# A change to a kernel

A Trainium2 kernel in raw Bass. Each change is traced through the code before it is run; then its result is given, and at the end why.

## The inputs

From the reference program:

~~~python
kernel_name = 'mk_perceiver_d1_seqx_r2_4b3488'
~~~

The reference program's inputs, by name, type and shape:

~~~text
x: float32 [32, 64, 512]
ctx_1024: float32 [32, 1601, 512]
L0_xattn_w_sim: float32 [1536]
L0_xattn_b_sim: float32 [1]
L0_xattn_W_qv: float32 [2048, 512]
L0_xattn_b_qv: float32 [512]
L0_attn_Wq: float32 [512, 512]
L0_attn_bq: float32 [512]
L0_attn_Wk: float32 [512, 512]
L0_attn_bk: float32 [512]
L0_attn_Wv: float32 [512, 512]
L0_attn_bv: float32 [512]
L0_attn_Wm: float32 [512, 512]
L0_attn_bm: float32 [512]
L0_ffn_w_router: float32 [8, 512]
L0_ffn_w1_stack: float32 [8, 512, 512]
L0_ffn_w2_stack: float32 [8, 512, 512]
L0_ffn_ws1: float32 [1024, 512]
L0_ffn_ws2: float32 [512, 1024]
~~~

## The kernel

This version passes the check below. Parts that the changes do not touch are left out, as marked.

~~~python
from contextlib import ExitStack
import concourse.bass as bass
from concourse import mybir
F32 = mybir.dt.float32
I32 = mybir.dt.int32
U32 = mybir.dt.uint32
F32R = mybir.dt.float32r
ALU = mybir.AluOpType
ACT = mybir.ActivationFunctionType
AX = mybir.AxisListType.X
P = 128
B, S, D = 32, 64, 512
J = 1601
T = B * S // P
KD = D // P
# ... lines 16 to 24 left out
FS = 1024
KF = FS // P
E, F = 8, 512
GT = (2 * B * S) // P + E - 1
# ... lines 29 to 34 stand in the diff
EPS = 1e-5
SCALE = float(HD) ** 0.5
MASKED = -1.0e12
BIG = 3.0e38
def perceiver_layer(nc, x, ctx_n, ctx_t, w1, w23, b_sim, w_qv, b_qv, wq, wk, wv, wm, b_qk, bv, bm,
# ... lines 40 to 43 left out
    with ExitStack() as stack:
        def sb(name, shape, dt=F32):
            return stack.enter_context(nc.sbuf_tensor(name, shape, dt))
        def sem(name):
            return stack.enter_context(nc.semaphore(name))
# ... lines 49 to 54 left out
        row_a = sb("row_a", [P, D])
        row_b = sb("row_b", [P, D])
        w23c = sb("w23c", [P, 2, KD])
        bqkc = sb("bqkc", [P, 2, KD])
        bsim = sb("bsim", [P, 1])
# ... lines 60 to 78 left out
        ARENA = 42528
        SPLIT = 21 * KD * P * 2
        with nc.sbuf_tensor("arena", [P, ARENA + T * D], F32) as arena:
            pass
        with nc.sbuf_tensor("raw_weights", [P, 4, KD, D], F32) as raw_weights:
# ... lines 84 to 87 left out
        with nc.sbuf_tensor("raw_ws2", [P, KF, D], F32) as raw_ws2:
            pass
        split_ws2 = sb("split_ws2", [P, 2, KF, D], F32R)
        sb("arena_rest", [P, ARENA + T * D - WS - 2 * KF * D])
        X = arena[:, ARENA:].rearrange("p (t d) -> p t d", d=D)
        used = [0]
        def at(lo):
            used[0] = lo
# ... lines 96 to 114 left out
        w_qv_sb = carve(4 * KD, D)
# ... lines 116 to 118 left out
        hc = carve(D)
        hc2 = carve(D)
# ... lines 121 to 152 left out
        ws2_sb = carve(KF, D)
        ws2_p = split_ws2[:, 1], split_ws2[:, 0]
# ... lines 155 to 157 left out
        raw_ws1 = raw_weights[:, 0:2].rearrange("p a k d -> p (a k d)").rearrange("p (k n) -> p k n", n=FS)
        ws1_lo = as_split(carve(KD, FS))
        at(4 * KD * D + 2 * D)
        ws1_hi = as_split(carve(KD, FS))
        ws1_p = ws1_hi, ws1_lo
        shT_p = [as_split(carve(KF, 2 * P)) for _ in range(2)]
        h2T_p = [as_split(carve(KD, 2 * P)) for _ in range(2)]
        relu = [row_a[:, :], row_b[:, :]]
# ... lines 166 to 194 left out
        inter = row_a[:, :]
        h2_l = row_b[:, :]
        h2T_l = [xgT, interT]
        shT_l = [arena[:, lo:lo + KF * P].rearrange("p (k n) -> p k n", n=P)
                 for lo in (6 * KD * D, 6 * KD * D + 3 * D)]
        assert KF * P == 2 * D
# ... lines 201 to 207 left out
        def group_bank(p, g):
            return bank(5 if isinstance(p, int) and p == 0 and g == 2 else 1 + g)
# ... lines 210 to 216 stand in the diff
        rows_in = sem("rows_in")
        w1_in, w2_in, wr_in = (sem(n) for n in ("w1_in", "w2_in", "wr_in"))
        pool_step, consts_ready = sem("pool_step"), sem("consts_ready")
        pool_go = sem("pool_go")
        dve_step = sem("dve_step")
        stats_ready = sem("stats_ready")
        var_ready, std_ready, ln_ready = sem("var_ready"), sem("std_ready"), sem("ln_ready")
        hc_ready, c_ready, hc2_ready, xb_ready = (
            sem(n) for n in ("hc_ready", "c_ready", "hc2_ready", "xb_ready"))
# ... lines 226 to 253 left out
        ws1_split, ws2_split, wsl_in = sem("ws1_split"), sem("ws2_split"), sem("wsl_in")
        ws1_in, ws2_in = sem("ws1_in"), sem("ws2_in")
# ... lines 256 to 269 left out
        x_v = x.rearrange("(t p) d -> p t d", p=P)
        out_v = out.rearrange("(t p) d -> p t d", p=P)
        block = stack.enter_context(nc.Block())
# ... lines 273 to 283 stand in the diff
                        src = ctx_t[bass.ds(2 * t + h, 1), k].rearrange("o p n -> p (o n)")
                        sp.dma_start(ctxT[h][:, k, :], src).then_inc(ctxT_in[k], 16)
            def load_ctx_N(t, first):
                for q in range(NP):
                    if not first:
                        sp.wait_ge(pv_done, NP * t + (q + 1 - NP))
                    for h in range(2):
                        one = ctx_n[bass.ds(2 * t + h, 1)].rearrange("o j d -> (o j) d")
                        if q < NP - 1:
                            n = JM // (NP - 1)
                            main = one[0:JM * P].rearrange("(p c) d -> p c d", c=JM)
                            sp.dma_start(ctxN[h][:, n * q:n * (q + 1), :],
# ... lines 296 to 307 stand in the diff
                    sp.dma_start(X[:, TX:TY, :], x_v[:, TX:TY, :]).then_inc(x_in[0], 16)
# ... lines 309 to 314 stand in the diff
            sp.wait_ge(sim_done, KD * (T))
            for dst, src in zip(w_raw, (wq, wk, wv, wm)):
                sp.dma_start(dst, src.rearrange("(k p) n -> p k n", p=P)).then_inc(attnw_in, 16)
            sp.wait_ge(c_ready, T)
            sp.dma_start(row_a[:, :], bv.partition_broadcast(P)).then_inc(rows_in, 16)
            sp.wait_ge(xb_ready, T)
            sp.dma_start(row_b[:, :], bm.partition_broadcast(P)).then_inc(rows_in, 16)
            sp.wait_ge(feats_done, T)
            sp.dma_start(raw_ws2[:, :, :], ws2t.rearrange("(k p) n -> p k n", p=P)).then_inc(ws2_in, 16)
# ... lines 324 to 331 left out
            sp.dma_start(raw_ws1, ws1t.rearrange("(k p) n -> p k n", p=P)).then_inc(ws1_in, 16)
# ... lines 333 to 337 left out
            for i in range(2):
                r = slice(TH // 2 * i, TH // 2 * (i + 1))
                sp.wait_ge(x3_ready, TH // 2 * (i + 1))
                sp.dma_start(away[:, r, :], X[:, r, :]).then_inc(x3_out[i], 16)
# ... lines 342 to 371 left out
            for lo, hi, dst, src in ((1, 1 + KD, ws1_sb, ws1t), (1 + KD, 1 + KD + KF, ws2_sb, ws2t)):
                with sp.Fori(lo, hi) as n:
                    for i in range(2):
                        slots(2 * n + i, i)
                    k = bass.ds(n - lo, 1)
                    sp.dma_start(dst[:, k, :], src.rearrange("(k p) n -> p k n", p=P)[:, k, :]).then_inc(wsl_in, 16)
            with sp.Fori(1 + KD + KF, GP - 1) as n:
# ... lines 379 to 383 left out
            sp.dma_start(X[:, 0:TH, :], x3_away.rearrange("(t p) d -> p t d", p=P)).then_inc(x3_back, 16)
            with sp.Fori(0, T - 2) as t:
                sp.wait_ge(mix_ready, t + 1)
                sp.dma_start(out_v[:, bass.ds(t, 1), :], X[:, bass.ds(t, 1), :]).then_inc(out_sem, 16)
            for t in (T - 2, T - 1):
                sp.wait_ge(mix_ready, t + 1)
                sp.wait_ge(x3_ready, t + 1)
                sp.dma_start(out_v[:, t:t + 1, :], X[:, t:t + 1, :]).then_inc(out_sem, 16)
            sp.wait_ge(out_sem, 16 * T)
        @block.gpsimd
        def _(pool):
# ... lines 395 to 407 left out
                                    base=-S, pattern=[[-1, S]], channel_multiplier=1).then_inc(consts_ready, 1)
            def copies(t, first):
# ... lines 410 to 419 stand in the diff
            pool.wait_ge(pv_done, NP * (T))
            for i in range(2):
                nc.gpsimd.memset(Kbd[i], 0.0).then_inc(kbd_zero, 1)
            pool.wait_ge(feats_done, T)
# ... lines 424 to 445 stand in the diff
            nc.gpsimd.iota(iota_k, pattern=[[P, T]], base=0, channel_multiplier=0,
# ... lines 447 to 449 left out
            with pool.Fori(0, T // 2) as n:
                for i in range(2):
# ... lines 452 to 454 left out
                    pool.sem_inc(pool_go, 1)
# ... lines 456 to 461 left out
            def gather(n, i, first):
                if not first:
                    pool.wait_ge(mix_ready, 4 * (n - 1) + i + 1)
                    pool.sem_inc(pool_go, 1)
# ... lines 466 to 468 left out
                pool.sem_inc(pool_go, 1)
# ... lines 470 to 475 left out
            with pool.Fori(1, T // 4) as n:
# ... lines 477 to 479 left out
        def _(act):
            def copy(o, i):
                return nc.scalar.activation(o, i, ACT.Copy)
            def sqrt_of_var(s, lo=0, hi=T):
                act.wait_ge(var_ready, s + 1)
                nc.scalar.activation(var[:, lo:hi], var[:, lo:hi], ACT.Sqrt).then_inc(std_ready, 1)
# ... lines 486 to 492 left out
            def normed_copy(t, i, first=False):
                act.wait_ge(qT_ready, KD * (t + 1))
                if not first:
                    act.wait_ge(feats_done, t - 1)
                copy(F1[i].rearrange("p a b -> p (a b)"), bank(4)).then_inc(F1_ready, 1)
            def after_scores(t, i, first=False, more=True):
                for g in (0, 2):
                    act.wait_ge(et_done, 4 * t + g + 1)
# ... lines 501 to 508 stand in the diff
                for h in range(2):
                    r = slice(S * h, S * (h + 1))
                    nc.scalar.activation(bexp[r, :],
# ... lines 512 to 517 stand in the diff
                act.wait_ge(hqT_done, t + 1)
                copy(F2.rearrange("p a b -> p (a b)"), bank(5)).then_inc(F2_ready, 1)
            def stage_a(t, i, more=True):
                attended_copy(t - 1)
                exp_scores(t, False)
                after_scores(t, i, more=more)
            sqrt_of_var(0, 0, 1)
# ... lines 525 to 533 stand in the diff
            stage_a(T - 2, 0)
            stage_a(T - 1, 1, more=False)
# ... lines 536 to 542 stand in the diff
            def h1_high(t, i, n):
                act.wait_ge(h1T_done, t + 1)
                if n is not None:
# ... lines 546 to 554 left out
            def keys(t, i, n, first):
# ... lines 556 to 558 left out
                for h in range(HG):
                    r = slice(HD * h, HD * (h + 1))
# ... lines 561 to 575 left out
            def stage_b(n, now, last, first=False, second=False, more=True):
                a = 2 * n
                if last:
                    pt_copy(a - 2, second)
                    exp_probs(a - 1, False)
                    attn_high(a - 2, 0, second)
                    pt_copy(a - 1, False)
                if now:
# ... lines 584 to 590 stand in the diff
                    h1_high(a + 2, 0, n + 1)
# ... lines 592 to 596 left out
            for i in range(1, 4):
# ... lines 598 to 604 stand in the diff
            def router(t, i, first, source=None):
# ... lines 606 to 609 left out
            stage_b(T // 2 - 1, True, True, more=False)
# ... lines 611 to 638 left out
            def shared(p, more=True):
                relu_of(p, 0)
                relu_of(p, 1)
                if more:
# ... lines 643 to 650 left out
            with act.Fori(3, TR // 2 - 1) as n:
                for i in range(2):
                    router(2 * n + i, i, False)
            for i in range(2):
# ... lines 655 to 661 stand in the diff
            relu_of(0, 2)
# ... lines 663 to 665 left out
            for t in range(TR, T):
# ... lines 667 to 673 left out
            with act.Fori(1, TA // 2 - 1) as p:
                shared(p)
            shared(TA // 2 - 1, more=False)
# ... lines 677 to 686 left out
            with act.Fori(1, GT) as g:
# ... lines 688 to 708 left out
        def _(dve):
# ... lines 710 to 715 left out
            def finish_norm(s, count, lo=0, hi=T):
                r = slice(lo, hi)
                dve.wait_ge(stats_ready, count)
                step(v.tensor_tensor(mean[:, r], stats[:, r, 1], stats[:, r, 4], ALU.add))
                step(v.tensor_scalar(mean[:, r], mean[:, r], 0.5, None, ALU.mult))
                step(v.tensor_tensor(dmean[:, r], stats[:, r, 1], stats[:, r, 4], ALU.subtract))
                step(v.tensor_tensor(dmean[:, r], dmean[:, r], dmean[:, r], ALU.mult))
                step(v.tensor_tensor(var[:, r], stats[:, r, 2], stats[:, r, 5], ALU.add))
                step(v.scalar_tensor_tensor(var[:, r], dmean[:, r], D / 4.0, var[:, r], ALU.mult, ALU.add))
                v.tensor_scalar(var[:, r], var[:, r], 1.0 / D, EPS, ALU.mult, ALU.add).then_inc(var_ready, 1)
                dve.wait_ge(std_ready, s + 1)
                step(v.reciprocal(rstd[:, r], var[:, r]))
                v.scalar_tensor_tensor(nmr[:, r], mean[:, r], -1.0, rstd[:, r], ALU.mult, ALU.mult
                                       ).then_inc(ln_ready, 1)
                dve.wait_ge(ln_ready, s + 1)
            def x_tile(t):
                return X[:, bass.ds(t, 1), :].rearrange("p o d -> p (o d)")
            def normed(o, t):
# ... lines 734 to 743 stand in the diff
                r = slice(S * h, S * (h + 1))
                step(v.memset(same_batch[r, r], 1.0))
            step(v.tensor_copy(causal[S:P, :], causal_b[S:P, :]))
            def norm_a(t, first):
                if not first:
# ... lines 749 to 754 stand in the diff
            def queries(t, first):
                dve.wait_ge(hcT_done, t + 1)
                if not first:
                    dve.wait_ge(sim_done, KD * (t))
                for k in range(KD):
                    v.tensor_scalar(qT[:, k, :], bank(4)[:, P * k:P * (k + 1)], w23c[:, 1, k:k + 1],
                                    w23c[:, 0, k:k + 1], ALU.mult, ALU.add).then_inc(qT_ready, 1)
            def maxima(t, first):
                dve.wait_ge(sim_done, KD * (t + 1))
                if not first:
                    dve.wait_ge(exp_done, t)
                    dve.wait_ge(bexp_ready, 3 * t)
                    dve.wait_ge(mxb_done, t)
                v.reduce_max(smax, ps[:, 0:4, :].rearrange("p a b -> p (a b)")[:, 0:J], AX).then_inc(max_ready, 1)
                dve.wait_ge(max_ready, t + 1)
                v.tensor_scalar(nsmax, smax, -1.0, None, ALU.mult).then_inc(nmax_ready, 1)
                dve.wait_ge(c_ready, t + 1)
                v.scalar_tensor_tensor(smx, smax, cdot, bsim[:, :], ALU.add, ALU.add).then_inc(smx_ready, 1)
                dve.wait_ge(smx_ready, t + 1)
                v.tensor_scalar(diag, ident[:, :], smx, None, ALU.mult).then_inc(diag_ready, 1)
            def batch_max(t, first):
                dve.wait_ge(mxb_done, t + 1)
                if not first:
                    dve.wait_ge(bexp_ready, 3 * t)
                for h in range(2):
                    r = slice(S * h, S * (h + 1))
                    v.reduce_max(bmax[r, :], bank(6)[r, S * h:S * (h + 1)], AX).then_inc(bmax_ready, 1)
                dve.wait_ge(bmax_ready, 2 * (t + 1))
                v.tensor_scalar(nbmax, bmax, -1.0, None, ALU.mult).then_inc(nbmax_ready, 1)
            def batch_weights(t, first):
                dve.wait_ge(bexp_ready, 3 * (t + 1))
                if not first:
                    dve.wait_ge(hb_done, t)
                v.reciprocal(brec, bsum).then_inc(brec_ready, 1)
                dve.wait_ge(brec_ready, t + 1)
                v.tensor_scalar(bmat, same_batch[:, :], ecol, brec, ALU.mult, ALU.mult).then_inc(bmat_ready, 1)
            def exp_copies(t, first):
                for g in (1, 3):
                    dve.wait_ge(et_done, 4 * t + g + 1)
                    if not first and g == 1:
                        dve.wait_ge(pv_done, NP * (t))
                    if g == 1:
                        v.tensor_copy(ET[:, 4:8, :].rearrange("p a b -> p (a b)"), bank(1)).then_inc(et_dve, 1)
                    else:
                        v.tensor_copy(ET[0:JT, JM, :], bank(3)[0:JT, 0:P]).then_inc(et_dve, 1)
            def attended(t, first):
                dve.wait_ge(exp_done, t + 1)
                v.reciprocal(rs, erow).then_inc(rs_ready, 1)
                dve.wait_ge(pv_done, NP * (t + 1))
                dve.wait_ge(rs_ready, t + 1)
                if not first:
                    dve.wait_ge(hqT_done, t)
                v.tensor_scalar(hq, bank(7), rs, None, ALU.mult).then_inc(hq_ready, 1)
            def features(t, i):
                dve.wait_ge(hb_done, t + 1)
                v.tensor_copy(hbar[:, :, :], bank(6).rearrange("p (k b s) -> p k b s", k=KD, b=2)[:, :, :, 0]
                              ).then_inc(hbar_ready, 1)
                dve.wait_ge(F1_ready, t + 1)
# ... lines 813 to 826 stand in the diff
            def other_chunks(t):
                for k in range(1, KD):
                    combined(t, k)
            def residual_a(t):
                dve.wait_ge(feats_done, t + 1)
                dve.wait_ge(xb_ready, t + 1)
# ... lines 833 to 844 stand in the diff
                    queries(t + 1, False)
                batch_weights(t, False)
                other_chunks(t - 1)
                residual_a(t - 1)
                if more:
# ... lines 850 to 877 stand in the diff
            stage_a(T - 2, 0)
            stage_a(T - 1, 1, more=False)
# ... lines 880 to 883 left out
            def low_part(o, src, high):
                return v.tensor_tensor(o, src.rearrange("p (k n) -> p k n", n=P), high.bitcast(F32), ALU.subtract)
            def h1_low(t, i):
                dve.wait_ge(h1hi_ready, t + 1)
                c = slice(P * i, P * (i + 1))
# ... lines 889 to 895 left out
                                       bqkc[:, row, 2 * j:2 * j + 2].unsqueeze(2).to_broadcast([P, 2, w]), ALU.add)
# ... lines 897 to 903 stand in the diff
            features(T - 1, (T - 1) % 2)
            combined(T - 1, 0)
            low_weights(0)
            other_chunks(T - 1)
            for i in range(2):
# ... lines 909 to 915 stand in the diff
                if not first:
# ... lines 917 to 923 left out
            def values(t, i, first):
# ... lines 925 to 927 left out
                for b in range(2):
                    rb = slice(S * b, S * (b + 1))
                    for e in range(2):
                        src = bank(3)[rb].rearrange("p (g e d) -> p g e d", e=2, d=HD)[:, :, e, :]
                        bias = row_a[rb].rearrange("p (g e d) -> p g e d", e=2, d=HD)[:, :, e, :]
                        v.tensor_tensor(Vbd[i][S * e:S * (e + 1), b, :, HD * e:HD * (e + 1)], src, bias,
                                        ALU.add).then_inc(vbd_ready, 1)
            def masked_scores(t, first):
# ... lines 936 to 944 left out
                v.tensor_tensor(sm, sm, rmax[:, :].unsqueeze(2).to_broadcast([P, H, S]), ALU.subtract
# ... lines 946 to 958 left out
            def residual_b(t):
# ... lines 960 to 963 left out
                row_stats(t).then_inc(stats_ready, 1)
            def stage_b(n, now, last, first=False, second=False, more=True):
# ... lines 966 to 976 left out
                if last:
                    attended_b(a - 2, second)
# ... lines 979 to 985 left out
                if second:
# ... lines 987 to 989 left out
                if more:
# ... lines 991 to 997 stand in the diff
                    attn_low(a - 1, 1)
# ... lines 999 to 1002 left out
                if more:
# ... lines 1004 to 1018 left out
            def norm_c(t, i, first=False):
                if not first:
# ... lines 1021 to 1027 stand in the diff
            stage_b(T // 2 - 1, True, True, more=False)
            masked_scores(T - 1, False)
# ... lines 1030 to 1048 left out
            for i in range(2):
                router(TR - 2 + i, i, False)
            assert TR == 12
# ... lines 1052 to 1056 left out
            def h2_low(p, i):
                dve.wait_ge(h2hi_ready, 2 * p + i + 1)
                c = slice(P * i, P * (i + 1))
# ... lines 1060 to 1063 left out
            def shared_low(p, g):
                dve.wait_ge(shhi_ready, 4 * p + g + 1)
                part = slice(2 * g, 2 * g + 2)
                dve.wait_ge(sq_ready, 4 * p + g + 1)
                v.tensor_tensor(shT_p[1][:, part, :].rearrange("p a b -> p (a b)"), relu[g % 2],
                                shT_p[0][:, part, :].rearrange("p a b -> p (a b)").bitcast(F32), ALU.subtract
                                ).then_inc(shlo_ready, 1)
            def residual_c(t, i):
                dve.wait_ge(shared_done, t + 1)
                v.tensor_tensor(x_tile(t), x_tile(t), bank(5 + i), ALU.add).then_inc(x3_ready, 1)
# ... lines 1074 to 1080 stand in the diff
            for i in range(2):
                norm_c(2 + i, i)
# ... lines 1083 to 1089 left out
            for i in range(2):
                router(TR + 2 + i, i, False)
# ... lines 1092 to 1099 left out
            def shared(p, more=True, norms=True, scatter=None):
                shared_start(p, more, norms)
                if scatter is not None:
                    scattered_norm(scatter)
                shared_rest(p)
                if scatter is not None:
                    scattered_norm(scatter + 1)
            def shared_start(p, more=True, norms=True):
                square(p, 0)
                square(p, 1)
                if more:
                    for i in range(2):
                        h2_low(p + 1, i)
                if norms:
# ... lines 1114 to 1133 left out
            v.tensor_tensor(pr2, lg[:, :, :], over_e(v0), ALU.subtract).then_inc(rexp_in, 1)
# ... lines 1135 to 1138 left out
            for probs, val, arg, onehot in ((pr, v0, e0, oh0), (pr2, v1, e1, oh1)):
                if probs is pr2:
# ... lines 1141 to 1171 left out
            while d < E:
                step(v.tensor_copy(b[:, 0:d], a[:, 0:d]))
                step(v.tensor_tensor(b[:, d:E], a[:, d:E], a[:, 0:E - d], ALU.add))
                a, b, d = b, (st1 if b is st0 else st0), 2 * d
            ends, first_tile = a, b
            step(v.tensor_tensor(first_tile, ends, nt, ALU.subtract))
            step(v.tensor_tensor(slotm, slotm, src, ALU.add))
            step(v.tensor_tensor(slotm, slotm, tot, ALU.subtract))
# ... lines 1180 to 1189 left out
            def scattered_norm(n):
                for i in range(2):
                    t = 2 * n + i
                    if not (isinstance(n, int) and n == 0):
# ... lines 1194 to 1200 left out
            with dve.Fori(2, 4) as p:
                shared(p, scatter=2 * p - 2)
            shared(4, norms=False, scatter=6)
            shared_start(TA // 2 - 1, more=False, norms=False)
# ... lines 1205 to 1209 left out
            def experts(g, i, now, last, following=None):
                if following is not None:
# ... lines 1212 to 1224 left out
            with dve.Fori(1, GP - 1) as n:
# ... lines 1226 to 1274 left out
        def _(pe):
# ... lines 1276 to 1285 left out
            def normed_T(t, first):
                pe.wait_ge(hc_ready, t + 1)
                if not first:
                    pe.wait_ge(F1_ready, t)
                transposes(bank(4), hc).then_inc(hcT_done, 1)
            def batch_means(t):
                pe.wait_ge(bmat_ready, t + 1)
                pe.wait_ge(hc2_ready, t + 1)
# ... lines 1294 to 1305 stand in the diff
                    pe.wait_ge(et_dve, 2 * t)
                for k in range(KD):
                    pe.wait_ge(ctxT_in[k], 32 * (t + 1))
                    for n, (at_j, w) in enumerate(JB):
                        for h in range(2):
# ... lines 1311 to 1319 stand in the diff
                pe.wait_ge(F3_ready, t + 1)
                for k in range(KD):
                    mm(bank(5), F3[:, k, :], w_qv_sb[:, 2 * KD + k, :], start=False, stop=False)
            def combined_chunk(t, i, k):
                if k == 0:
                    pe.wait_ge(F1_ready, t + 1)
                pe.wait_ge(wc_ready, 2 * (KD * t + k + 1))
                for h in range(2):
                    r = slice(S * h, S * (h + 1))
                    last = mm(bank(5)[r, :], F1[i][:, k, r], Wc[:, h, :], start=False, stop=(k == KD - 1))
                if k < KD - 1:
                    last.then_inc(wc_used, 1)
                else:
                    last.then_inc(feats_done, 1)
            def spread_max(t, first=False):
                pe.wait_ge(diag_ready, t + 1)
                if not first:
                    pe.wait_ge(hbar_ready, t)
                mm(bank(6)[:, 0:P], ones[:, :], diag, start=True, stop=True).then_inc(mxb_done, 1)
            def exp_T(t):
                pe.wait_ge(exp_done, t + 1)
                for c in range(JC):
                    w = P if c < JM else JT
                    last = nc.tensor.transpose(bank(c // 4)[0:w, P * (c % 4):P * (c % 4 + 1)],
# ... lines 1344 to 1350 stand in the diff
                    w = P if c < JM else JT
                    if c == 0:
# ... lines 1353 to 1361 left out
                    for h in range(2):
                        last = mm(bank(7)[S * h:S * (h + 1), :], ET[0:w, c, S * h:S * (h + 1)], ctxN[h][0:w, c, :],
# ... lines 1364 to 1379 stand in the diff
                    normed_T(t + 1, False)
                attend(t, i)
                if more:
                    similarities(t + 1, False)
            normed_T(0, True)
# ... lines 1385 to 1395 stand in the diff
            stage_a(T - 1, 1, more=False)
            attended_T(T - 1, False)
            batch_means(T - 1)
            for i in range(2):
                normed_T_b(i, i)
            features(T - 1)
            for k in range(KD):
                combined_chunk(T - 1, 1, k)
            PASSES = ((0, 0), (0, 1), (1, 0))
            def split_rows(dst, lhs, rhs, arrived=None):
                n = lhs[0].shape[1]
                for k in range(n):
                    if arrived is not None:
                        arrived(k)
                    for i, (a, b) in enumerate(PASSES):
                        last = mm(dst, lhs[a][:, k, :], rhs[b][:, k, :],
                                  start=(k + i == 0), stop=(k == n - 1 and i == 2))
                return last
            def project(dst, w, j, tokens):
                for m in range(2):
                    c = slice(P * (2 * j + m), P * (2 * j + m + 1))
# ... lines 1417 to 1439 left out
            def project_out(t, i):
                pe.wait_ge(ahi_ready, t + 1)
                pe.wait_ge(alo_ready, t + 1)
                split_rows(bank(7), attnT[i], wm_p).then_inc(out_done, 1)
# ... lines 1444 to 1450 left out
            def project_v(i):
                split_rows(bank(3), [p[:, :, P * i:P * (i + 1)] for p in h1T], wv_p).then_inc(v_done, 1)
            def stage_b(n, now, last, first=False, second=False, more=True):
# ... lines 1454 to 1460 left out
                if last:
                    pe.wait_ge(p_ready, a - 1)
                    if not second:
# ... lines 1464 to 1492 left out
                if last:
# ... lines 1494 to 1496 left out
                    if second:
# ... lines 1498 to 1519 left out
            stage_b(1, True, True, second=True)
            with pe.Fori(2, T // 2 - 1) as n:
                stage_b(n, True, True)
            stage_b(T // 2 - 1, True, True, more=False)
# ... lines 1524 to 1582 left out
            for i in range(2):
                router_T(TR - 2 + i, i, False)
                router(TR - 3 + i, 1 - i)
            router(TR - 1, 1)
            def shared_first(p, first=False, second=False):
                pe.wait_ge(h2hi_ready, 2 * (p + 1))
                pe.wait_ge(h2lo_ready, 2 * (p + 1))
                for g in range(KF // 2):
                    if not first:
                        pe.wait_ge(relu_ready, 4 * p + g - 3)
                    if (first or second) and g == 2:
                        pe.wait_ge(lg_read, 3 if second else 2)
                    project(group_bank(p, g), ws1_p, g, h2T_p).then_inc(sh_done, 1)
            def shared_second(p, i, first=False):
# ... lines 1597 to 1601 left out
                split_rows(bank(5 + i), [a[:, :, P * i:P * (i + 1)] for a in shT_p], ws2_p,
                           arrived if i == 0 else None).then_inc(shared_done, 1)
            def shared(p, second=False, more=True):
                shared_first(p)
                for i in range(2):
                    if more:
# ... lines 1608 to 1614 stand in the diff
            for t in range(TR, T):
                if t == TR + 1:
                    pe.wait_ge(relu_ready, 1)
                router_T(t, t % 2, False, late_bank[t % 2])
                if t == TR + 1:
                    pe.wait_ge(relu_ready, 3)
                if t > TR:
                    router(t - 1, 1 - t % 2)
            router(T - 1, 1)
            shared_first(1, second=True)
            pe.wait_ge(msk_ready, 1)
            flat = msk.rearrange("p a b -> p (a b)")
            mm(bank(6)[:, 0:T * E], earlier[:, :], flat, start=True, stop=True)
# ... lines 1628 to 1634 stand in the diff
            shared_second(0, 1, first=True)
            with pe.Fori(2, TA // 2 - 1) as p:
                shared(p)
            shared(TA // 2 - 1, more=False)
            def expert(g):
                return pe.value_load(eg_i[0:1, bass.ds(g, 1)], min_val=0, max_val=E - 1)
            def experts(g, now, last, second=False, between=None):
                if last:
                    pe.wait_ge(inter_ready, g)
                    if not second:
# ... lines 1645 to 1653 left out
                if between is not None:
                    between()
                if last:
                    e = expert(g - 1)
                    if second:
                        pe.wait_ge(w2_in, 96)
                    pe.wait_ge(iT_ready, g)
                    if not second:
# ... lines 1662 to 1673 left out
            experts(1, True, True, second=True)
            with pe.Fori(2, GT - 1) as g:
# ... lines 1676 to 1694 left out
            def first_of_last():
                pe.wait_ge(wsl_in, 16 * (KD + KF))
# ... lines 1697 to 1699 left out
            experts(GT - 1, True, True, between=lambda: last_T(0))
            experts(GT, False, True, between=first_of_last)
# ... lines 1702 to 1712 left out
def kernel(x, ctx_1024, L0_xattn_w_sim, L0_xattn_b_sim, L0_xattn_W_qv, L0_xattn_b_qv, L0_attn_Wq, L0_attn_bq,
# ... lines 1714 to 1726 left out
    ins = {
# ... lines 1728 to 1730 left out
        "w1": w_sim[0:D],
        "w23": np.stack([cols(w_sim[D:2 * D]), cols(w_sim[2 * D:])], axis=1),
        "b_sim": np.asarray(L0_xattn_b_sim),
        "w_qv": np.asarray(L0_xattn_W_qv),
# ... lines 1735 to 1752 left out
~~~

## The check

Each version is built for the chip and then run in the instruction-level simulator with its race detector on. The run must end, and the outputs must be finite and agree with the reference within bounds. A version can fail by a data race, a semaphore race, a deadlock, NaN or inf, wrong values, a read of memory that it has not written, or a refusal by the build. The simulator fills memory that was never written with NaN and refuses most reads of bytes that still belong to an earlier tile. The race detector takes semaphore waits and drains, with what follows from them, as order. Queue order serves between TensorE's matmuls and transposes, except in the row-tile case below; on another engine it does not order a compute instruction's write after an earlier compute instruction's read, whatever the distance. It also counts as data races, when nothing orders them, two engines on one PSUM bank and 32-partition quadrant, reads included; two matmuls from different row tiles of one tiling mode into one bank and quadrant; and two Pool instructions in which different Q7 cores both read or both write the same 16 partitions, the cores being counted from each operand's start partition. A wait on an engine's compute instruction covers its earlier compute instructions. Most reads of SBUF or PSUM bytes last written under another tensor's name are refused, padding included.

## Change 1, to the kernel above

~~~diff
--- before.py
+++ after.py
@@ -29,6 +29,7 @@
 GP = GT // 2
 TR = T - 4
 TX = 7
+TW = 3
 TY = (TX + T) // 2
 TA = 3 * T // 4
 TH = T // 2
@@ -210,7 +211,7 @@
         def logits(g):
             return bank(3 + 2 * (g % 2))
         x_in = [sem(f"x_in{i}") for i in range(2)]
-        const_in, wqv_in = sem("const_in"), sem("wqv_in")
+        x_early, const_in, wqv_in, wqv_ends_in = (sem(n) for n in ("x_early", "const_in", "wqv_in", "wqv_ends_in"))
         ctxT_in = [sem(f"ctxT_in{k}") for k in range(KD)]
         ctxN_in = [sem(f"ctxN_in{q}") for q in range(NP)]
         attnw_in = sem("attnw_in")
@@ -273,11 +274,9 @@
         @block.sync
         def _(sp):
             sp.dma_start(X[:, 0:1, :], x_v[:, 0:1, :]).then_inc(x_in[0], 16)
-            sp.dma_start(w23c[:, :, :], w23).then_inc(const_in, 16)
-            sp.dma_start(bsim[:, :], b_sim.partition_broadcast(P)).then_inc(const_in, 16)
-            sp.dma_start(row_a[:, :], w1.partition_broadcast(P)).then_inc(const_in, 16)
-            def load_ctx_T(t, first):
-                for k in range(KD):
+            sp.dma_start(w23c[:, :, :], w23).then_inc(x_in[0], 16)
+            def load_ctx_T(t, first, lo=0, hi=KD):
+                for k in range(lo, hi):
                     if not first:
                         sp.wait_ge(sim_done, KD * t + (k + 1 - KD))
                     for h in range(2):
@@ -296,12 +295,18 @@
                                          main[:, n * q:n * (q + 1), :]).then_inc(ctxN_in[q], 16)
                         else:
                             sp.dma_start(ctxN[h][0:JT, JM, :], one[JM * P:J]).then_inc(ctxN_in[q], 16)
-            load_ctx_T(0, True)
-            sp.dma_start(X[:, 1:TX, :], x_v[:, 1:TX, :]).then_inc(rows_in, 16)
+            load_ctx_T(0, True, 0, 1)
+            sp.dma_start(bsim[:, :], b_sim.partition_broadcast(P)).then_inc(const_in, 16)
+            sp.dma_start(row_a[:, :], w1.partition_broadcast(P)).then_inc(const_in, 16)
+            load_ctx_T(0, True, 1, KD)
+            sp.dma_start(X[:, 1:TW, :], x_v[:, 1:TW, :]).then_inc(x_early, 16)
+            load_ctx_N(0, True)
             sp.dma_start(row_b[:, :], b_qv.partition_broadcast(P)).then_inc(rows_in, 16)
             sp.dma_start(bqkc[:, :, :], b_qk).then_inc(rows_in, 16)
-            load_ctx_N(0, True)
-            sp.dma_start(w_qv_sb, w_qv.rearrange("(k p) n -> p k n", p=P)).then_inc(wqv_in, 16)
+            w_qv_v = w_qv.rearrange("(k p) n -> p k n", p=P)
+            sp.dma_start(w_qv_sb[:, KD:3 * KD, :], w_qv_v[:, KD:3 * KD, :]).then_inc(wqv_in, 16)
+            sp.dma_start(w_qv_sb[:, 0:KD, :], w_qv_v[:, 0:KD, :]).then_inc(wqv_ends_in, 16)
+            sp.dma_start(w_qv_sb[:, 3 * KD:4 * KD, :], w_qv_v[:, 3 * KD:4 * KD, :]).then_inc(wqv_ends_in, 16)
             for t in range(1, TX - 1):
                 load_ctx_T(t, False)
                 if t == TX - 3:
@@ -309,6 +314,8 @@
                 if t == TX - 2:
                     sp.dma_start(X[:, TY:T, :], x_v[:, TY:T, :]).then_inc(x_in[1], 16)
                 load_ctx_N(t, False)
+                if t == 1:
+                    sp.dma_start(X[:, TW:TX, :], x_v[:, TW:TX, :]).then_inc(x_early, 16)
             with sp.Fori(TX - 1, T) as t:
                 load_ctx_T(t, False)
                 load_ctx_N(t, False)
@@ -410,10 +417,12 @@
                 pool.wait_ge(hc_ready, t + 1)
                 if not first:
                     pool.wait_ge(hb_done, t)
+                pool.sem_inc(pool_go, 1)
+                nc.gpsimd.tensor_copy(hc2, hc).then_inc(hc2_ready, 1)
+                if first:
+                    pool.wait_ge(rows_in, 32)
                 xt = X[:, bass.ds(t, 1), :].rearrange("p o d -> p (o d)")
                 nc.gpsimd.tensor_tensor(xt, xt, row_b[:, :], ALU.add).then_inc(xb_ready, 1)
-                nc.gpsimd.tensor_copy(hc2, hc).then_inc(hc2_ready, 1)
-            pool.wait_ge(rows_in, 48)
             copies(0, True)
             with pool.Fori(1, T) as t:
                 copies(t, False)
@@ -424,22 +433,29 @@
             for i in range(2):
                 nc.gpsimd.memset(Vbd[i], 0.0).then_inc(vbd_zero, 1)
             nc.gpsimd.memset(zero, 0.0).then_inc(zero_ready, 1)
-            pool.wait_ge(rows_in, 80)
+            pool.wait_ge(rows_in, 64)
             def add_bm(t):
                 pool.wait_ge(h1_ready, t + 1)
                 xt = X[:, bass.ds(t, 1), :].rearrange("p o d -> p (o d)")
                 nc.gpsimd.tensor_tensor(xt, xt, row_b[:, :], ALU.add).then_inc(xb2_ready, 1)
-            def split_weights(lo, hi, raw, loaded, done):
-                pool.wait_ge(loaded, 16)
-                nc.gpsimd.tensor_copy(hi, raw).then_inc(done, 1)
-                pool.wait_ge(done, 1)
-                nc.gpsimd.tensor_tensor(lo, raw, hi.bitcast(F32), ALU.subtract).then_inc(done, 1)
+            def split_rows(lo, hi, raw, k, done):
+                one = slice(k, k + 1)
+                nc.gpsimd.tensor_copy(hi[:, one, :], raw[:, one, :]).then_inc(done, 1)
+                pool.wait_ge(done, 2 * k + 1)
+                nc.gpsimd.tensor_tensor(lo[:, one, :], raw[:, one, :], hi[:, one, :].bitcast(F32), ALU.subtract
+                                        ).then_inc(done, 1)
             with pool.Fori(0, T // 4) as t:
                 add_bm(t)
-            split_weights(ws2_p[1], ws2_p[0], raw_ws2[:, :, :], ws2_in, ws2_split)
-            with pool.Fori(T // 4, T) as t:
+            pool.wait_ge(ws2_in, 16)
+            for t in range(T // 4, T // 4 + KF):
+                split_rows(ws2_p[1], ws2_p[0], raw_ws2, t - T // 4, ws2_split)
                 add_bm(t)
-            split_weights(ws1_lo, ws1_hi, raw_ws1, ws1_in, ws1_split)
+            with pool.Fori(T // 4 + KF, T) as t:
+                add_bm(t)
+            pool.wait_ge(ws1_in, 16)
+            halves = [w.rearrange("p k (a n) -> p (k a) n", a=2) for w in (ws1_lo, ws1_hi, raw_ws1)]
+            for k in range(2 * KD):
+                split_rows(*halves, k, ws1_split)
             pool.wait_ge(out_done, T)
             nc.gpsimd.iota(iota_m8, pattern=[[1, E]], base=-E, channel_multiplier=0,
                            allow_small_or_imprecise_dtypes=True).then_inc(iota_ready, 1)
@@ -501,8 +517,6 @@
                     if not first and g == 0:
                         act.wait_ge(pv_done, NP * (t))
                     copy(ET[:, 4 * g:4 * g + 4, :].rearrange("p a b -> p (a b)"), bank(g)).then_inc(et_act, 1)
-                if first:
-                    sqrt_of_var(1, 1, TX)
                 act.wait_ge(nbmax_ready, t + 1)
                 if not first:
                     act.wait_ge(bmat_ready, t)
@@ -512,6 +526,8 @@
                                          bank(6)[r, S * h:S * (h + 1)], ACT.Exp, bias=nbmax[r, :],
                                          accum_out=bsum[r, :]).then_inc(bexp_ready, 1)
                 nc.scalar.activation(ecol, smx, ACT.Exp, bias=nbmax).then_inc(bexp_ready, 1)
+                if first:
+                    sqrt_of_var(1, 1, TW)
                 if more:
                     normed_copy(t + 1, 1 - i, first)
             def attended_copy(t):
@@ -525,9 +541,11 @@
             normed_copy(0, 0, True)
             exp_scores(0, True)
             after_scores(0, 0, first=True)
-            for t in range(1, TX - 1):
+            stage_a(1, 1)
+            sqrt_of_var(2, TW, TX)
+            for t in range(2, TX - 1):
                 stage_a(t, t % 2)
-            sqrt_of_var(2, TX, T)
+            sqrt_of_var(3, TX, T)
             with act.Fori((TX - 1) // 2, T // 2 - 1) as n:
                 for i in range(2):
                     stage_a(2 * n + i, i)
@@ -536,7 +554,7 @@
             def round_weights(i):
                 act.wait_ge(attnw_in, 64)
                 nc.scalar.activation(w_hi[i], w_raw[i], ACT.Copy).then_inc(w_hi_ready, 1)
-            sqrt_of_var(3, 0, T - 1)
+            sqrt_of_var(4, 0, T - 1)
             attended_copy(T - 1)
             round_weights(0)
             act.wait_ge(pv_done, NP * T)
@@ -584,7 +602,7 @@
                     keys(a, 0, n, first)
                     keys(a + 1, 1, n, first)
                 if now and not more:
-                    sqrt_of_var(5, 0, TR)
+                    sqrt_of_var(6, 0, TR)
                 if last:
                     attn_high(a - 1, 1, second)
                 if more:
@@ -598,7 +616,7 @@
                 round_weights(i)
             act.wait_ge(kbd_zero, 2)
             stage_b(0, True, False, first=True)
-            sqrt_of_var(4, T - 1, T)
+            sqrt_of_var(5, T - 1, T)
             stage_b(1, True, True, second=True)
             with act.Fori(2, T // 2 - 1) as n:
                 stage_b(n, True, True)
@@ -655,7 +673,7 @@
                 h2_high(0, i, True)
             for i in range(2):
                 router(TR - 2 + i, i, False)
-            sqrt_of_var(6, TR, T)
+            sqrt_of_var(7, TR, T)
             relu_of(0, 0, True)
             relu_of(0, 1, True)
             shared_high(0, 0, True)
@@ -734,10 +752,9 @@
                 return v.tensor_scalar(o, x_tile(t), rstd[:, bass.ds(t, 1)], nmr[:, bass.ds(t, 1)], ALU.mult, ALU.add)
             def row_stats(t):
                 return v.bn_stats(stats[:, bass.ds(t, 1), :].rearrange("p o s -> p (o s)"), x_tile(t))
-            dve.wait_ge(x_in[0], 16)
+            dve.wait_ge(x_in[0], 32)
             row_stats(0).then_inc(stats_ready, 1)
             finish_norm(0, 1, 0, 1)
-            dve.wait_ge(const_in, 48)
             dve.wait_ge(consts_ready, 5)
             step(v.memset(same_batch[:, :], 0.0))
             for h in range(2):
@@ -749,6 +766,9 @@
                     dve.wait_ge(hcT_done, t)
                     dve.wait_ge(hc2_ready, t)
                 normed(hc, t).then_inc(hc_ready, 1)
+                if not first:
+                    row_dot(t)
+            def row_dot(t):
                 dve.wait_ge(hc_ready, t + 1)
                 v.scalar_tensor_tensor(Wc[:, 0, :], hc, 1.0, row_a[:, :], ALU.mult, ALU.mult,
                                        accum_out=cdot).then_inc(c_ready, 1)
@@ -813,14 +833,14 @@
                 dve.wait_ge(F2_ready, t + 1)
                 v.tensor_tensor(F3.rearrange("p a b -> p (a b)"), F1[i].rearrange("p a b -> p (a b)"),
                                 F2.rearrange("p a b -> p (a b)"), ALU.mult).then_inc(F3_ready, 1)
-            def combined(t, k, first=False):
+            def combined(t, k, first=False, ahead=2):
                 if k > 0:
                     dve.wait_ge(wc_used, (KD - 1) * t + k)
                 else:
                     dve.wait_ge(hbar_ready, t + 1)
-                    dve.wait_ge(c_ready, min(t + 3, T) if isinstance(t, int) else t + 3)
+                    dve.wait_ge(c_ready, min(t + ahead + 1, T) if isinstance(t, int) else t + ahead + 1)
                 if first:
-                    dve.wait_ge(wqv_in, 16)
+                    dve.wait_ge(wqv_ends_in, 32)
                 for h in range(2):
                     v.scalar_tensor_tensor(Wc[:, h, :], w_qv_sb[:, 3 * KD + k, :], hbar[:, k, h:h + 1],
                                            w_qv_sb[:, k, :], ALU.mult, ALU.add).then_inc(wc_ready, 1)
@@ -833,12 +853,17 @@
                 v.tensor_tensor(x_tile(t), x_tile(t), bank(5), ALU.add).then_inc(x1_ready, 1)
                 dve.wait_ge(x1_ready, t + 1)
                 row_stats(t).then_inc(stats_ready, 1)
-            def stage_a(t, i, second=False, more=True):
+            def early_features(t, i, first=False):
+                features(t, i)
+                combined(t, 0, first, ahead=1)
+                other_chunks(t)
+                residual_a(t)
+            def stage_a(t, i, more=True):
                 maxima(t, False)
                 features(t - 1, 1 - i)
                 if more:
                     norm_a(t + 1, False)
-                combined(t - 1, 0, second)
+                combined(t - 1, 0)
                 batch_max(t, False)
                 exp_copies(t, False)
                 if more:
@@ -850,28 +875,49 @@
                     attended(t, False)
             norm_a(0, True)
             queries(0, True)
+            dve.wait_ge(const_in, 32)
+            row_dot(0)
             maxima(0, True)
-            dve.wait_ge(rows_in, 48)
-            for t in range(1, TX):
+            dve.wait_ge(x_early, 16)
+            for t in range(1, TW):
                 row_stats(t).then_inc(stats_ready, 1)
             batch_max(0, True)
             exp_copies(0, True)
-            finish_norm(1, TX, 1, TX)
+            batch_weights(0, True)
+            finish_norm(1, TW, 1, TW)
             norm_a(1, False)
             queries(1, False)
-            batch_weights(0, True)
             attended(0, True)
-            stage_a(1, 1, second=True)
-            for t in range(2, TX - 2):
+            early_features(0, 0, first=True)
+            maxima(1, False)
+            norm_a(2, False)
+            batch_max(1, False)
+            exp_copies(1, False)
+            queries(2, False)
+            batch_weights(1, False)
+            attended(1, False)
+            early_features(1, 1)
+            dve.wait_ge(x_early, 32)
+            for t in range(TW, TX):
+                row_stats(t).then_inc(stats_ready, 1)
+            maxima(2, False)
+            finish_norm(2, TX + 2, TW, TX)
+            norm_a(3, False)
+            batch_max(2, False)
+            exp_copies(2, False)
+            queries(3, False)
+            batch_weights(2, False)
+            attended(2, False)
+            for t in range(3, TX - 2):
                 stage_a(t, t % 2)
-            dve.wait_ge(x_in[0], 32)
+            dve.wait_ge(x_in[0], 48)
             with dve.Fori(TX, TY) as t:
                 row_stats(t).then_inc(stats_ready, 1)
             stage_a(TX - 2, (TX - 2) % 2)
             dve.wait_ge(x_in[1], 16)
             with dve.Fori(TY, T) as t:
                 row_stats(t).then_inc(stats_ready, 1)
-            finish_norm(2, T + TX - 2, TX, T)
+            finish_norm(3, T + TX - 2, TX, T)
             with dve.Fori((TX - 1) // 2, T // 2 - 1) as n:
                 for i in range(2):
                     stage_a(2 * n + i, i)
@@ -897,7 +943,7 @@
             def low_weights(i):
                 dve.wait_ge(w_hi_ready, i + 1)
                 v.tensor_tensor(w_lo[i], w_raw[i], w_hi[i].bitcast(F32), ALU.subtract).then_inc(w_lo_ready, 1)
-            finish_norm(3, 2 * T - 1, 0, T - 1)
+            finish_norm(4, 2 * T - 1, 0, T - 1)
             for i in range(2):
                 norm_b(i, i, True)
             attended(T - 1, False)
@@ -909,7 +955,7 @@
                 h1_low(i, i)
             low_weights(1)
             residual_a(T - 1)
-            dve.wait_ge(rows_in, 80)
+            dve.wait_ge(rows_in, 64)
             dve.wait_ge(vbd_zero, 2)
             def queries_b(n, j, first):
                 dve.wait_ge(q_done, 2 * n + j + 1)
@@ -991,7 +1037,7 @@
                     norm_b(a + 2, 0)
                     norm_b(a + 3, 1)
                 elif now:
-                    finish_norm(5, 2 * T + TR, 0, TR)
+                    finish_norm(6, 2 * T + TR, 0, TR)
                 if now:
                     values(a, 0, first)
                 if last:
@@ -1021,7 +1067,7 @@
                     dve.wait_ge(h2T_done, t - 1)
                 normed(h2[i], t).then_inc(h2_ready, 1)
             stage_b(0, True, False, first=True)
-            finish_norm(4, 2 * T, T - 1, T)
+            finish_norm(5, 2 * T, T - 1, T)
             stage_b(1, True, True, second=True)
             with dve.Fori(2, T // 2 - 1) as n:
                 stage_b(n, True, True)
@@ -1074,7 +1120,7 @@
             copy_logits(1)
             for i in range(2):
                 h2_low(0, i)
-            finish_norm(6, 3 * T, TR, T)
+            finish_norm(7, 3 * T, TR, T)
             for i in range(2):
                 router(TR + i, i, False)
             copy_logits(2)
@@ -1294,12 +1340,12 @@
                 for k in range(KD):
                     last = mm(bank(6)[:, P * k:P * (k + 1)], hc2[:, P * k:P * (k + 1)], bmat, start=True, stop=True)
                 last.then_inc(hb_done, 1)
-            def attended_T(t, first):
+            def attended_T(t, first=False):
                 pe.wait_ge(hq_ready, t + 1)
                 if not first:
                     pe.wait_ge(x1_ready, t)
                 transposes(bank(5), hq).then_inc(hqT_done, 1)
-            def similarities(t, first):
+            def similarities(t, first, between=None):
                 pe.wait_ge(qT_ready, KD * (t + 1))
                 if not first:
                     pe.wait_ge(et_act, 2 * t)
@@ -1311,9 +1357,11 @@
                             last = mm(bank(n)[S * h:S * (h + 1), 0:w], qT[:, k, S * h:S * (h + 1)],
                                       ctxT[h][:, k, at_j:at_j + w], start=(k == 0), stop=(k == KD - 1))
                     last.then_inc(sim_done, 1)
-            def features(t, second=False):
+                    if between is not None:
+                        between(k)
+            def features(t, first=False):
                 pe.wait_ge(F2_ready, t + 1)
-                if second:
+                if first:
                     pe.wait_ge(wqv_in, 16)
                 for k in range(KD):
                     mm(bank(5), F2[:, k, :], w_qv_sb[:, KD + k, :], start=(k == 0), stop=False)
@@ -1344,7 +1392,7 @@
                                                expS[:, P * c:P * c + w], ident[:, :])
                     if c % 4 == 3 or c == JC - 1:
                         last.then_inc(et_done, 1)
-            def attend(t, i, first=False):
+            def attend(t, i, first=False, alone=False):
                 if not first:
                     pe.wait_ge(hq_ready, t)
                 for c in range(JC):
@@ -1364,16 +1412,21 @@
                                   start=(c == 0), stop=(c == JC - 1))
                     if c % 3 == 2 or c == JC - 1:
                         last.then_inc(pv_done, 1)
-                    if c % 3 == 2 and not first:
+                    if c % 3 == 2 and not alone:
                         combined_chunk(t - 1, 1 - i, c // 3)
             pe.wait_ge(consts_ready, 5)
             def normed_T_b(t, i):
                 pe.wait_ge(h1_ready, t + 1)
                 transposes(bank(i), h1[i]).then_inc(h1T_done, 1)
-            def stage_a(t, i, second=False, more=True):
-                attended_T(t - 1, second)
+            def early_features(t, first=False):
+                attended_T(t, first)
+                batch_means(t)
+                features(t, first)
+                similarities(t + 1, False, between=lambda k: combined_chunk(t, t % 2, k))
+            def stage_a(t, i, more=True):
+                attended_T(t - 1)
                 batch_means(t - 1)
-                features(t - 1, second)
+                features(t - 1)
                 spread_max(t)
                 exp_T(t)
                 if more:
@@ -1385,11 +1438,21 @@
             similarities(0, True)
             spread_max(0, first=True)
             exp_T(0)
-            attend(0, 0, first=True)
+            attend(0, 0, first=True, alone=True)
             normed_T(1, False)
-            similarities(1, False)
-            stage_a(1, 1, second=True)
-            with pe.Fori(1, T // 2 - 1) as n:
+            early_features(0, first=True)
+            spread_max(1)
+            exp_T(1)
+            normed_T(2, False)
+            attend(1, 1, alone=True)
+            early_features(1)
+            spread_max(2)
+            exp_T(2)
+            attend(2, 0, alone=True)
+            normed_T(3, False)
+            similarities(3, False)
+            stage_a(3, 1)
+            with pe.Fori(2, T // 2 - 1) as n:
                 for i in range(2):
                     stage_a(2 * n + i, i)
             stage_a(T - 2, 0)
@@ -1608,7 +1671,7 @@
                         tokens_T_c(p + 1, i)
                 for i in range(2):
                     shared_second(p - 1, i, second)
-            pe.wait_ge(ws1_split, 2)
+            pe.wait_ge(ws1_split, 4 * KD)
             shared_first(0, first=True)
             for i in range(2):
                 tokens_T_c(1, i)
@@ -1628,7 +1691,7 @@
             mm(bank(6)[:, T * E:2 * T * E], ones[:, :], flat, start=True, stop=True).then_inc(prefix_done, 1)
             for i in range(2):
                 tokens_T_c(2, i)
-            pe.wait_ge(ws2_split, 2)
+            pe.wait_ge(ws2_split, 2 * KF)
             pe.wait_ge(lg_read, T // KD)
             shared_second(0, 0, first=True)
             pe.wait_ge(prefix_read, 2)
~~~

### Trace

1. The hunks in order.
- Constants: `TW = 3` added; T=16, KD=4, TX=7, TY=11, TR=12.
- Semaphores: `x_early` and `wqv_ends_in` are new.
- SP head: `w23c` moves to `x_in[0]`; `const_in` now covers `bsim` and `row_a` only; `load_ctx_T` takes a chunk range.
- SP loads: X[1:3] and X[3:7] go on `x_early`; `rows_in` carries `row_b` and `bqkc`, then bv and bm; `w_qv_sb` comes in three pieces on two semaphores.
- Pool `copies`: the `hc2` copy goes first, a `pool_go` increment is added, and the `rows_in` wait is inside.
- Pool weight splits: row by row, counting `ws2_split` to 16 and `ws1_split` to 16.
- ACT `after_scores(0)`: `sqrt_of_var(1, 1, TW)` follows the batch exps.
- ACT main order: `stage_a(1, 1)`, `sqrt_of_var(2, TW, TX)`, then stages 2 to 5; later norm indices rise by one.
- DVE: `row_dot` is separate; `combined` takes `ahead`; `early_features` is new; the opening sequence is rewritten; norms are renumbered.
- PE: `early_features`, `between` in `similarities`, `alone` in `attend`; new split counts.

2. Load semaphores. `x_in[0]`: X[0] and `w23c` give 32, matching `dve.wait_ge(x_in[0], 32)`. X[7:11] makes 48, and it is issued at t=4 after `sim_done` waits that need DVE to have passed the 32 wait. `const_in` is 32 before `row_dot(0)`, the first reader of `row_a`, and before `maxima(0)` reads `bsim`. These close.

3. `x_early`: could the second load meet the first wait? It is issued at t=1 after `load_ctx_N(1)`, whose last wait is `pv_done` 5. That count needs `attend(0)`, which needs the DVE copies in `exp_copies(0)`, issued after `dve.wait_ge(x_early, 16)`. Ordered. `rows_in`: 32, then 64 after bv and bm. bv waits `c_ready` 16, which needs later `hc2` copies from Pool past its 32 wait. Ordered.

4. `Wc[:, 0, :]` is scratch for `row_dot`. In `early_features(0)`, `combined(0, 0, ahead=1)` waits `c_ready` 2, which is `row_dot(1)` finished in `norm_a(1)`. `residual_a(0)` waits `feats_done` 1 before `row_dot(2)` overwrites `Wc`. `hc` itself is rewritten by `norm_a(2)` after `maxima(1)` waits `c_ready` 2. Both hazards are covered by waits.

5. Stats counts. Rows 0, 1, 2 give 3 = TW. `residual_a(0)` and `residual_a(1)` give 5, and rows 3 to 6 give 9 = `TX + 2`. Stages 3 and 4 give 11, rows 7 to 10 give 15, stage 5 gives 16, rows 11 to 15 give 21 = `T + TX - 2`. Ten more residuals give 31 = `2 * T - 1`. The counts agree.

6. First trip of the new order, tile 0. PE runs `attend(0, alone=True)`, `normed_T(1)`, `attended_T(0)`. DVE has issued `batch_weights(0)`, `finish_norm(1, TW, 1, TW)`, `norm_a(1)`, `queries(1)`, `attended(0)`. Does ACT match? After `ecol` it waits `var_ready` 2, supplied by `finish_norm(1)`, which waited only for `bexp_ready` 3 before it. ACT then makes F1 for tile 1 after `qT_ready` 8, and enters `stage_a(1, 1)`, whose `attended_copy(0)` gives `F2_ready` 1. DVE's `features(0)` gets that count. PE then does `features(0)` and `similarities(1)` with chunks; `feats_done` reaches 1 and `residual_a(0)` passes. Tile 0 completes.

7. Tile 1. DVE runs `maxima(1)`, `norm_a(2)`, `batch_max(1)`, `exp_copies(1)`, `queries(2)`, `batch_weights(1)`, `attended(1)`. ACT in `stage_a(1, 1)` does `exp_scores(1)`, the ET copies, the batch exps and `normed_copy(2, 0)`, which waits `qT_ready` 12 and `feats_done` 1. All are supplied. ACT leaves `stage_a(1, 1)`, with `F2_ready` at 1 and `F1_ready` at 3.

8. Next on DVE: `early_features(1, 1)`. Its `features(1, 1)` contains `dve.wait_ge(F2_ready, t + 1)`, that is 2. Who raises it to 2? Only `copy(F2..., bank(5)).then_inc(F2_ready, 1)` in `attended_copy(1)`. That call is the first line of ACT's `stage_a(2, 0)`, as `attended_copy(t - 1)`.

9. What stands before it on ACT? The printed order is `stage_a(1, 1)`, `sqrt_of_var(2, TW, TX)`, `for t in range(2, TX - 1): stage_a(t, t % 2)`. `sqrt_of_var(2, ...)` begins with `act.wait_ge(var_ready, s + 1)`, that is 3. `var_ready` rises once per `finish_norm`: norms 0 and 1 give 2. The third is `finish_norm(2, TX + 2, TW, TX)`, which DVE issues after `early_features(1, 1)`, the `x_early` 32 wait, rows 3 to 6 and `maxima(2)`.

10. So DVE waits in `features(1, 1)` for `F2_ready` 2, behind ACT's wait for `var_ready` 3, which DVE would raise only later. PE does not break the cycle: `attended_T(1)` runs, then `features(1)` waits the same `F2_ready` 2. Could another `F2_ready` increment exist? The printed ACT code calls `attended_copy` only inside `stage_a` and later for `T - 1`, and the `after_scores` body makes none. By the Trainium skill's overview, each engine has its own instruction stream and they synchronise only through semaphores, so nothing else lets ACT pass its wait. The cycle holds on every schedule.

11. Remaining places. `w_qv_sb` middle rows wait `wqv_in` 16 on PE; the ends wait `wqv_ends_in` 32 on DVE. The `ws1_split` total is 2*8 = 16 = `4 * KD`, and `ws2_split` is 2*8 = 16 = `2 * KF`. Pool's `add_bm` ranges 0–3, 4–11, 12–15 cover 16 tiles. Lines that might wait on `pool_go` are left out. None of the printed lines fails earlier.

12. Weighing: the load, scratch and count checks close. The ACT–DVE cycle at tile 1 (`sqrt_of_var(2)` before `attended_copy(1)`, against `features(1)` before `finish_norm(2)`) is certain and comes early. The forecast is a hang.

Verdict before the run: it deadlocks (chance of passing: 3 in 100).

### Result

The version deadlocked.

~~~text
DeadlockException: Deadlock detected!
simulate(): machine quiescent with 40 timeline(s) still parked — deadlock:
  core 0 I-1099: parked on SemWait { wait: SyncWait { sync_type: semaphore, id: 125, ant_name: Some("var_ready"), wait_mode: sem_ge_imm, wait_value: Some(3), wait_reg: None }, receive_overhead_ns: 8 }
  core 0 I-136: parked on SemWait { wait: SyncWait { sync_type: semaphore, id: 135, ant_name: Some("sim_done"), wait_mode: sem_ge_imm, wait_value: Some(9), wait_reg: None }, receive_overhead_ns: 0 }
  core 0 I-1888: parked on SemWait { wait: SyncWait { sync_type: semaphore, id: 148, ant_name: Some("F2_ready"), wait_mode: sem_ge_imm, wait_value: Some(2), wait_reg: None }, receive_overhead_ns: 7 }
  core 0 I-4030: parked on SemWait { wait: SyncWait { sync_type: semaphore, id: 148, ant_name: Some("F2_ready"), wait_mode: sem_ge_imm, wait_value: Some(2), wait_reg: None }, receive_overhead_ns: 29 }
[cut]
~~~

## Trying a fix

Steps 8 to 10 found this: ACT is parked on `var_ready` 3 in `sqrt_of_var(2, TW, TX)`, DVE and PE on `F2_ready` 2 (visible lines; list cut). The root must follow `attended_copy(1)` but precede tile 2's `nbmax_ready` wait, since DVE runs `finish_norm(2)` before `batch_max(2)`.

~~~diff
--- before.py
+++ after.py
@@ -543,6 +543,9 @@
             after_scores(0, 0, first=True)
             stage_a(1, 1)
+            attended_copy(1)
+            exp_scores(2, False)
             sqrt_of_var(2, TW, TX)
-            for t in range(2, TX - 1):
+            after_scores(2, 0)
+            for t in range(3, TX - 1):
                 stage_a(t, t % 2)
             sqrt_of_var(3, TX, T)
~~~

`attended_copy(1)` now supplies `F2_ready` 2, DVE reaches `maxima(2)`, which feeds `exp_scores(2)`, and `finish_norm(2)` then meets its root before `batch_max(2)`. No count changes, and PE's tile 2 order fits: `exp_copies(2)` precedes the `hcT_done` 4 wait. The later norm positions also match. The remaining risk is a fault that the early hang hid, most likely in left-out waits on `ws1_split`, `ws2_split` or `pool_go`; it looks moderate. Chance of passing: 82 in 100.

The patched version passed the check.

The run confirms that the cycle is gone and that no left-out wait on the split counts or `pool_go` fails; it does not test a chip, where the patched version was not run. The patch cures the fault with one moved call and no added wait, and the rest of the change stays. Tile 2's batch exps still stand behind the root on ACT. The body of `exp_scores` is left out, so that it waits for nothing that DVE issues after `finish_norm(2)` is borne out by the pass and not by a printed line. By the printed lines the root could also stand just before `exp_scores(2, False)`; that was not run.

## Why change 1 failed

The rule comes from the code's waits and the Trainium skill's overview: engines run separate streams joined only by semaphores. The skill's hang guide lists unsatisfiable waits as a cause, so a chip would hang too. Before the change, ACT issued the root of norm 2 after stage 5, whose `attended_copy(4)` had already fed DVE's `features(4)`, the last one ahead of `finish_norm(2, T + TX - 2, TX, T)`.

The trace in hindsight. The trace's verdict was right, and steps 8 to 10 decided it.

Step 6 is false in "which waited only for `bexp_ready` 3 before it": `finish_norm(1, TW, 1, TW)` itself waits for `stats_ready` 3, and `batch_weights(0, True)` holds the `bexp_ready` wait. Both are met, so nothing changes. The other counts recompute: 3, 5, 9, 11, 15, 16, 21, 31 for the stats; 16 for each split.

The result settles that no other `F2_ready` increment rescued ACT. Step 3's `pv_done` 5 uses `NP`, whose definition is left out; the thirteen chunks imply 5. Step 11 left `pool_go` open; the pass of the patched version closes it for the checker.

To carry over. When a norm's square root or another two-engine exchange is moved among pipeline stages, write each engine's waits and increments in issue order and check that no awaited count is raised only after its producer waits for something that the waiting engine issues after its own wait.
